# A change to a kernel

A Trainium2 kernel in Tile for eight cores. Each change is traced through the code before it is run; then its result is given, and at the end why.

## The inputs

From the reference program:

~~~python
kernel_name = 'mk_conv_preact_d1_conv_nchw8_9882b9'
_drawn_inputs = setup_float32
def setup_float32(seed: int = 0):
    np.random.seed(seed)
    _w = jnp.asarray
    def _rec_inputs():
        import jax
        import jax.numpy as jnp
        _gk = jax.random.key(0)
        x = -0.000125 + 0.9999 * jax.random.normal(jax.random.fold_in(_gk, 1), (32, 8, 256, 512), jnp.float32)
        return x
    x = _rec_inputs()
    def _L0_conv_setup():
        import jax, jax.numpy as jnp
        import numpy as np
        T, B, N, D = (32, 8, 256, 512)
        TAU = 2.0
        VTH = 1.0
        ALPHA = 4.0
        def _spike(v):
            s = jax.nn.sigmoid(ALPHA * v)
            return s + jax.lax.stop_gradient((v > 0).astype(v.dtype) - s)
        key = jax.random.key(0)
        k0, k1, k2 = jax.random.split(key, 3)
        scale = 1.0 / np.sqrt(D)
        return {'x': jax.random.normal(k0, (T, B, N, D), jnp.float32), 'tr_mx': jnp.zeros((B, N, D), jnp.float32), 'W_lif': jax.random.normal(k1, (D, D), jnp.float32) * scale, 'b_lif': jnp.zeros((D,), jnp.float32), 'W_rec': jax.random.normal(k2, (D, D), jnp.float32) * scale, 'b_rec': jnp.zeros((D,), jnp.float32)}
    _L0_conv_all = _L0_conv_setup()
    _L0_conv_in = {k: v for k, v in _L0_conv_all.items() if k in ('tr_mx', 'W_lif', 'b_lif', 'W_rec', 'b_rec', )}
    del _L0_conv_all
    return {
        "x": x,
        "L0_conv_tr_mx": _L0_conv_in["tr_mx"],
        "L0_conv_W_lif": _L0_conv_in["W_lif"],
        "L0_conv_b_lif": _L0_conv_in["b_lif"],
        "L0_conv_W_rec": _L0_conv_in["W_rec"],
        "L0_conv_b_rec": _L0_conv_in["b_rec"],
    }
def setup_float32(seed=0):
    import zlib
    import numpy as np
    out = dict(_drawn_inputs(seed))
    spreads = {'L0_conv_tr_mx': (0.0, 0.587), 'L0_conv_b_lif': (0.0, 0.1), 'L0_conv_b_rec': (0.0, 0.1)}
    factors = {}
    for name, (base, spread) in spreads.items():
        noise = np.random.default_rng([zlib.crc32(name.encode()), seed]).standard_normal(out[name].shape)
        drawn = base * np.exp(spread * noise) if base else spread * noise
        out[name] = jnp.asarray(drawn.astype(out[name].dtype))
    for name, factor in factors.items():
        out[name] = (out[name] * factor).astype(out[name].dtype)
    return out
def setup_inputs():
    return {k: jnp.asarray(v).astype(jnp.bfloat16) for k, v in setup_float32(0).items()}
~~~

## The kernel

This version passes the check below.

~~~python
import ml_dtypes
import numpy as np
from concourse import bass, mybir
from concourse.libnrt import (
    PhysicalAddress,
    get_dma_mask_from_physical,
    logical_to_physical_core_id,
)
A = mybir.AluOpType
AF = mybir.ActivationFunctionType
ET = mybir.EngineType
BF = mybir.dt.bfloat16
F32 = mybir.dt.float32
T, B, N, D = 32, 8, 256, 512
NARM = 256
RING = 5
BATCHES = [1, 1, 1, 1, 2, 2, 4, 4, 8, 8]
LOCAL = 4
def input_shard_spec():
    return {
        "x": (None, ("core_a", "core_b"), None, None),
        "L0_conv_tr_mx": (("core_a", "core_b", "hbm"), None, None),
    }
def _consts():
    c = np.zeros((128, 40), np.float32)
    c[:, 0:32] = 2.0 ** np.arange(32)[None, :]
    c[:, 32] = 1.0
    c[65, 33] = -1.0
    return c
def _constb():
    c = np.zeros((128, 384), np.float32)
    c[:, 0:128] = np.eye(128)
    c[:, [128 + 64, 128 + 65, 128 + 96]] = -1.0
    c[:, [256 + 0, 256 + 32]] = 1.0
    return c.astype(ml_dtypes.bfloat16)
def _sel():
    s = np.zeros((8, 8, 128), np.float32)
    for r in range(8):
        s[r, 2 * (r // 2) : 2 * (r // 2) + 2, :] = 1.0 / (2 * N * D)
    return s.reshape(64, 128)
def kernel(tc, ins, outs):
    nc = tc.nc
    x, out = ins["x"], outs[0]
    consts = nc.inline_tensor(_consts(), name="gn_consts")
    constb = nc.inline_tensor(_constb(), name="gn_constb")
    seld = nc.inline_tensor(_sel(), name="gn_sel")
    pid = nc.sync.partition_id()
    own = pid % 2
    batch_of, starts = {}, []
    t0 = 0
    for j, n in enumerate(BATCHES):
        starts.append(t0)
        for t in range(t0, t0 + n):
            batch_of[t] = j
        t0 += n
    with (
        tc.tile_pool(name="const", bufs=1) as cp,
        tc.tile_pool(name="work", bufs=2) as wp,
        tc.tile_pool(name="pst", bufs=1, space=bass.MemoryType.PSUM) as pst,
        tc.tile_pool(name="ps1", bufs=2, space=bass.MemoryType.PSUM) as ps1,
        tc.tile_pool(name="ps2", bufs=2, space=bass.MemoryType.PSUM) as ps2,
        tc.tile_pool(name="pss", bufs=1, space=bass.MemoryType.PSUM) as pss,
    ):
        ring = [cp.tile([128, 8, 2 * D], BF, name=f"ring{i}") for i in range(RING)]
        recvs = {j: cp.tile([8, 2 * n], F32, name=f"recv{j}") for j, n in enumerate(BATCHES) if starts[j] >= LOCAL}
        xs, xo = {}, {}
        cst = cp.tile([128, 40], F32, name="cst")
        onesn = cp.tile([128, 128], F32, name="onesn")
        half = cp.tile([128, 32], F32, name="half")
        cbf = cp.tile([128, 384], BF, name="cbf")
        sel = cp.tile([8, 128], F32, name="sel")
        wl = cp.tile([128, 4, D], BF, name="wl")
        wr = cp.tile([128, 4, D], BF, name="wr")
        bl = cp.tile([1, D], BF, name="bl")
        br = cp.tile([128, 2, D], BF, name="br")
        lst = cp.tile([128, D], BF, name="lst")
        warm = cp.tile([128, 512], BF, name="warm")
        ident = cbf[:, 0:128]
        def load_x(t):
            src = x[t, bass.ds(own, 1)].rearrange("o (p q) d -> p (o q d)", q=2)
            xs[t] = cp.tile([128, 2 * D], BF, name=f"x{t}", )
            nc.sync.dma_start(out=xs[t][:], in_=src)
        def load_other(t):
            src = x[t, bass.ds(1 - own, 1)].rearrange("o (p q) d -> p (o q d)", q=2)
            xo[t] = wp.tile([128, 2 * D], BF, name=f"xo{t}", tag="xo", bufs=4)
            nc.sync.dma_start(out=xo[t][:], in_=src)
        with (
            tc.collective(
                replica_groups=[list(range(8))],
                shared_outs=[r[:] for r in ring] + [r[:] for r in recvs.values()],
                sems=len(BATCHES) + 2 * RING + 1,
            ) as cc,
            tc.manual_schedule(),
        ):
            st_sems = cc.sems[: len(BATCHES)]
            arr_sems = cc.sems[len(BATCHES) : len(BATCHES) + RING]
            credits = cc.sems[len(BATCHES) + RING : len(BATCHES) + 2 * RING]
            told = cc.sems[-1]
            parts = {}
            negm, rstd, rs2, R = {}, {}, {}, {}
            def part(j, o=""):
                if (j, o) not in parts:
                    parts[j, o] = cp.tile([128, 2 * BATCHES[j]], F32, name=f"part{o}{j}")
                return parts[j, o]
            def add_up(t, src, o="", on_dve=False):
                j = batch_of[t]
                i = t - starts[j]
                p = part(j, o)[:, i : i + 1]
                if on_dve:
                    jd = wp.tile([128, 2 * D], BF, name="jd", bufs=1)
                    nc.vector.tensor_scalar(jd[:], src[:], 1.0, 0.0, op0=A.mult, op1=A.add, accum_out=p)
                else:
                    ja = wp.tile([128, 2 * D], BF, name="ja", bufs=1)
                    nc.scalar.activation(ja[:], src[:], AF.Identity, accum_out=p)
            def square_up(t, src, o=""):
                j = batch_of[t]
                n, i = BATCHES[j], t - starts[j]
                ja = wp.tile([128, 2 * D], BF, name="ja", bufs=1)
                nc.scalar.activation(ja[:], src[:], AF.Square, accum_out=part(j, o)[:, n + i : n + i + 1])
            def stats_send(j):
                n = BATCHES[j]
                loc = pss.tile([1, 2 * n], F32, name="loc", tag="st")
                nc.tensor.matmul(loc[:], cst[:, 32:33], part(j)[:], start=True, stop=True)
                mine = cp.tile([1, 2 * n], F32, name=f"mine{j}")
                nc.scalar.copy(mine[:], loc[:])
                inc = cc.remote_dma_broadcast_einops(
                    recvs[j][:], mine[:], remote_sem=st_sems[j], repeat="R p f -> S (R p) f"
                )
                cc.wait_inc(st_sems[j], inc, acquire=[recvs[j][:]])
            def stats_finish(j):
                n, s0 = BATCHES[j], starts[j]
                tot = pss.tile([128, 2 * n], F32, name="tot", tag="st")
                if s0 < LOCAL:
                    nc.tensor.matmul(tot[:], onesn[:], part(j)[:], start=True, stop=False)
                    nc.tensor.matmul(tot[:], onesn[:], part(j, "o")[:], start=False, stop=True)
                else:
                    nc.tensor.matmul(tot[:], sel[:], recvs[j][:], start=True, stop=True)
                ms = cp.tile([128, 2 * n], F32, name=f"ms{j}")
                m, e2 = ms[:, 0:n], ms[:, n : 2 * n]
                nm = cp.tile([128, n], F32, name=f"nm{j}")
                ve = cp.tile([128, n], F32, name=f"ve{j}")
                rd = cp.tile([128, n], F32, name=f"rd{j}")
                r2 = cp.tile([128, n], F32, name=f"r2{j}")
                sd = cp.tile([128, n], F32, name=f"sd{j}")
                rr = cp.tile([128, n], BF, name=f"rr{j}")
                for i in range(n):
                    t = s0 + i
                    negm[t] = nm[:, i : i + 1]
                    rstd[t] = rd[:, i : i + 1]
                    rs2[t] = r2[:, i : i + 1]
                    R[t] = rr[:, i : i + 1]
                nc.vector.tensor_copy(ms[:], tot[:])
                yield
                nc.vector.scalar_tensor_tensor(ve[:], m, -1.0, m, op0=A.mult, op1=A.mult)
                nc.vector.tensor_scalar(nm[:], m, -1.0, None, op0=A.mult)
                yield
                nc.vector.tensor_tensor(ve[:], ve[:], e2, op=A.add)
                nc.vector.tensor_copy(rr[64:128, :], ms[64:128, 0:n])
                yield
                nc.vector.tensor_scalar(ve[:], ve[:], 0.0, 1e-5, op0=A.max, op1=A.add)
                nc.vector.tensor_tensor(rr[96:128, :], ms[96:128, 0:n], rr[96:128, :], op=A.subtract)
                nc.gpsimd.tensor_tensor(rd[:], ve[:], half[:, 0:n], op=A.pow)
                yield
                nc.vector.tensor_tensor(sd[:], ve[:], rd[:], op=A.mult)
                nc.vector.tensor_tensor(r2[:], rd[:], cst[:, s0 : s0 + n], op=A.mult)
                yield
                nc.vector.tensor_copy(rr[0:64, :], sd[0:64, :])
                yield
                nc.vector.tensor_tensor(rr[32:64, :], sd[32:64, :], rr[32:64, :], op=A.subtract)
            pending = []
            def small(k=1):
                for _ in range(k):
                    while pending:
                        try:
                            next(pending[0])
                            break
                        except StopIteration:
                            pending.pop(0)
            xT, xm, p1, g = {}, {}, {}, {}
            state = {}
            def transposed(src):
                pt = pst.tile([128, 4, 256], BF, name="pt")
                for k in range(4):
                    for q in range(2):
                        nc.tensor.transpose(
                            pt[:, k, q * 128 : (q + 1) * 128], src[:, q * D + k * 128 : q * D + (k + 1) * 128], ident
                        )
                return pt
            def first(t):
                pt = transposed(xs[t])
                xT[t] = wp.tile([128, 4, 256], BF, name="xT", bufs=3)
                if t == 0:
                    nc.vector.tensor_scalar(
                        xT[t][:], pt[:], 1.0, 0.0, op0=A.mult, op1=A.add, accum_out=part(0)[:, 0:1]
                    )
                elif t < LOCAL:
                    nc.scalar.activation(xT[t][:], pt[:], AF.Identity, accum_out=part(batch_of[t])[:, 0:1])
                else:
                    nc.scalar.activation(xT[t][:], pt[:], AF.Copy)
            def center(t):
                xm[t] = wp.tile([128, 4, 256], BF, name="xm")
                nc.scalar.activation(xm[t][:], xT[t][:], AF.Identity, bias=negm[t])
            def shifted(t):
                nc.gpsimd.tensor_tensor(xs[t][:], xs[t][:], br[:].rearrange("p q d -> p (q d)"), op=A.add)
            def product_raw(t):
                p1[t] = ps1.tile([128, 4, 256], F32, name="p1")
                for e in range(4):
                    for k in range(4):
                        nc.tensor.matmul(
                            p1[t][:, e, :],
                            wl[:, k, e * 128 : (e + 1) * 128],
                            xT[t][:, k, :],
                            start=(k == 0 and e % 2 == 0),
                            stop=False,
                        )
            def product_bias(t):
                for e in range(4):
                    nc.tensor.matmul(
                        p1[t][:, e, :],
                        lst[:, e * 128 : (e + 1) * 128],
                        R[t].broadcast_to([128, 256]),
                        start=False,
                        stop=(e % 2 == 1),
                    )
            def charge(t):
                Y = wp.tile([128, 4, 256], F32, name="Y", bufs=1)
                nc.vector.scalar_tensor_tensor(Y[:], p1[t][:], rs2[t], state["u"][:], op0=A.mult, op1=A.add)
                state["Y"] = Y
            def gate(t):
                g[t] = wp.tile([128, 4, 256], BF, name="g")
                nc.vector.scalar_tensor_tensor(
                    g[t][:], state["Y"][:], float(2.0 ** (t + 1)), xm[t][:], op0=A.is_le, op1=A.mult
                )
            def reset(t):
                u = wp.tile([128, 4, 256], F32, name="u")
                nc.vector.scalar_tensor_tensor(
                    u[:], state["Y"][:], float(2.0 ** (t + 1)), state["Y"][:], op0=A.is_le, op1=A.mult
                )
                state["u"] = u
            p2s = {}
            def second(t):
                for q in range(2):
                    p2 = ps2.tile([128, D], F32, name="p2")
                    for k in range(4):
                        nc.tensor.matmul(
                            p2[:], g[t][:, k, q * 128 : (q + 1) * 128], wr[:, k, :], start=(k == 0), stop=(k == 3)
                        )
                    p2s[t, q] = p2
            def final(t, q):
                nc.vector.scalar_tensor_tensor(
                    ring[t % RING][:, 0, q * D : (q + 1) * D],
                    p2s.pop((t, q))[:],
                    rstd[t],
                    xs[t][:, q * D : (q + 1) * D],
                    op0=A.mult,
                    op1=A.add,
                )
            def phys(lg, r, par):
                return PhysicalAddress.from_phys(logical_to_physical_core_id(lg - lg % 8 + r, par, trn_type="TRN2"))
            def engines_for(me, peers):
                masks = {i: get_dma_mask_from_physical(me.phys, peers[i].phys) for i in range(1, 8)}
                engs = {}
                for i in sorted(masks, key=lambda i: bin(masks[i]).count("1")):
                    engs[i] = next(e for e in range(16) if masks[i] >> e & 1 and e not in engs.values())
                return engs
            def ship(t):
                s, nxt = t % RING, (t + 1) % RING
                slot = ring[s]
                for arm in tc.SwitchCoreId([ET.Pool], n=NARM):
                    lg, par = arm.logical, arm.node_id_4 & 1
                    r = lg % 8
                    peers = [phys(lg, i, par) for i in range(8)]
                    if r != 0:
                        mask = get_dma_mask_from_physical(arm.pa.phys, peers[0].phys)
                        if t >= RING:
                            cc.wait_inc(credits[s], 1, block_collective=True)
                        cc.remote_dma(
                            slot[:, r, :],
                            slot[:, 0, :],
                            remote_sem=arr_sems[s],
                            pid=peers[0].pnc,
                            routing_id=peers[0].rid,
                            dma_engine_mask=mask,
                        )
                    else:
                        if t == 0:
                            cc.wait_entry_barrier(synchronizes=[slot[:]])
                        if RING <= t + 1 < T:
                            engs = engines_for(arm.pa, peers)
                            cc.remote_sem_update(
                                credits[nxt],
                                pid=peers[1].pnc,
                                routing_id=peers[1].rid,
                                dma_engine_mask=1 << engs[1],
                                release=[ring[nxt][:]],
                                local_sem=told,
                            )
                            cc.remote_dma_fused(
                                [
                                    bass.RemoteDMATransfer(
                                        dma_engine_mask=1 << engs[i],
                                        srcs=[],
                                        dsts=[
                                            bass.Dst(None, rid=peers[i].rid, pnc=peers[i].pnc, write_sem=credits[nxt].sem)
                                        ],
                                        alu_op=bass.HOSTGEN_ALU_COPY,
                                    )
                                    for i in range(2, 8)
                                ],
                                local_sem=told,
                            )
                        if t == T - 1:
                            cc.wait_inc(told, 7 * (T - RING), block_collective=True)
                        tot = sum(bin(get_dma_mask_from_physical(p.phys, peers[0].phys)).count("1") for p in peers[1:])
                        cc.wait_inc(arr_sems[s], tot, acquire=[slot[:]])
            def store(t):
                with tc.If(pid == 0):
                    nc.sync.dma_start(out=out[t].rearrange("b (p q) d -> p b (q d)", q=2), in_=ring[t % RING][:])
            nc.vector.memset(warm[:], 0.0)
            nc.vector.memset(onesn[:], 1.0 / (2 * N * D))
            nc.vector.memset(half[:], -0.5)
            mem = cp.tile([128, 2 * D], BF, name="mem")
            nc.scalar.dma_start(out=cbf[:], in_=constb[:, :])
            nc.scalar.dma_start(out=wl[:], in_=ins["L0_conv_W_lif"][:, :].rearrange("(k p) e -> p k e", p=128))
            nc.scalar.dma_start(out=bl[:], in_=ins["L0_conv_b_lif"][:].rearrange("(o d) -> o d", o=1))
            nc.scalar.activation(warm[:, 0:8], warm[:, 0:8], AF.Square)
            load_x(0)
            load_other(0)
            nc.gpsimd.dma_start(out=cst[:], in_=consts[:, :])
            load_x(1)
            load_other(1)
            nc.sync.dma_start(out=mem[:], in_=ins["L0_conv_tr_mx"][0].rearrange("(p q) d -> p (q d)", q=2))
            load_x(2)
            load_other(2)
            nc.sync.dma_start(out=wr[:], in_=ins["L0_conv_W_rec"][:, :].rearrange("(k p) e -> p k e", p=128))
            nc.gpsimd.dma_start(
                out=br[:],
                in_=ins["L0_conv_b_rec"][:].rearrange("(o q d) -> o q d", o=1, q=1).broadcast_to([128, 2, D]),
            )
            nc.sync.dma_start(out=sel[:], in_=seld[bass.ds(pid * 8, 8), :])
            load_x(3)
            load_other(3)
            for t in range(4, T):
                load_x(t)
            wps = ps2.tile([128, D], F32, name="p2")
            for i in range(8):
                nc.tensor.matmul(wps[:], warm[:, 0:128], warm[:], start=True, stop=True)
            first(0)
            square_up(0, xs[0])
            add_up(0, xo[0], "o", True)
            square_up(0, xo[0], "o")
            rows = ps2.tile([128, D], F32, name="p2")
            for k in range(4):
                nc.tensor.matmul(rows[:], cbf[:, 128:256], wl[:, k, :], start=(k == 0), stop=False)
            nc.tensor.matmul(rows[:], cbf[0:1, 256:384], bl[:], start=False, stop=True)
            rowh = wp.tile([128, D], BF, name="rowh", bufs=1)
            nc.scalar.copy(rowh[:], rows[:])
            nc.vector.scalar_tensor_tensor(lst[:], rowh[:], cst[:, 33:34], rows[:], op0=A.mult, op1=A.add)
            product_raw(0)
            fin = stats_finish(0)
            for _ in fin:
                pass
            memt = transposed(mem)
            u0 = wp.tile([128, 4, 256], F32, name="u")
            nc.scalar.activation(u0[:], memt[:], AF.Copy)
            state["u"] = u0
            center(0)
            product_bias(0)
            shifted(0)
            add_up(1, xo[1], "o", True)
            first(1)
            square_up(1, xs[1])
            square_up(1, xo[1], "o")
            done = LOCAL
            def ahead(k):
                nonlocal done
                for _ in range(k):
                    if done < T:
                        add_up(done, xs[done])
                        square_up(done, xs[done])
                        done += 1
                        if done == T or batch_of[done] != batch_of[done - 1]:
                            stats_send(batch_of[done - 1])
            def ship_out(t):
                ship(t)
                store(t)
            for t in range(T):
                late = t < LOCAL
                charge(t)
                if late:
                    product_raw(t + 1)
                    first(t + 2)
                    if t + 2 < LOCAL:
                        square_up(t + 2, xs[t + 2])
                        square_up(t + 2, xo[t + 2], "o")
                    if t > 0:
                        final(t - 1, 1)
                        ship_out(t - 1)
                    gate(t)
                    if starts[batch_of[t + 1]] == t + 1:
                        pending.append(stats_finish(batch_of[t + 1]))
                        small()
                    second(t)
                    reset(t)
                    small()
                    if t + 2 < LOCAL:
                        add_up(t + 2, xo[t + 2], "o", True)
                    small(2)
                    final(t, 0)
                    small(9)
                    product_bias(t + 1)
                    center(t + 1)
                    shifted(t + 1)
                    ahead(1 if t < 2 else 2)
                    continue
                if t + 2 < T:
                    j = batch_of[t + 2]
                    if starts[j] == t + 2:
                        pending.append(stats_finish(j))
                        small()
                    first(t + 2)
                if t > 0:
                    final(t - 1, 1)
                    ship_out(t - 1)
                small()
                gate(t)
                small()
                if t + 1 < T:
                    center(t + 1)
                    shifted(t + 1)
                    product_raw(t + 1)
                    product_bias(t + 1)
                second(t)
                reset(t)
                small()
                final(t, 0)
                small(9)
                ahead(2 if t % 2 else 1)
            final(T - 1, 1)
            ship_out(T - 1)
~~~

## The check

Each version is built for the chip and then run in the instruction-level simulator with its race detector on. The run must end, and the outputs must be finite and agree with the reference within bounds. A version can fail by a data race, a semaphore race, a deadlock, NaN or inf, wrong values, a read of memory that it has not written, or a refusal by the build. The simulator fills memory that was never written with NaN and refuses most reads of bytes that still belong to an earlier tile. Tile gives a tile its slot at its first write; tiles of one tag take their slots in the order in which the code first writes them, while other ready work may be reordered; a deadlock over slots is found when the kernel is built.

## Change 1, to the kernel above

~~~diff
--- before.py
+++ after.py
@@ -14,8 +14,10 @@
 T, B, N, D = 32, 8, 256, 512
 NARM = 256
 RING = 5
+EARLY = 12
 BATCHES = [1, 1, 1, 1, 2, 2, 4, 4, 8, 8]
 LOCAL = 4
+SUMMED = 6
 def input_shard_spec():
     return {
         "x": (None, ("core_a", "core_b"), None, None),
@@ -76,9 +78,11 @@
         lst = cp.tile([128, D], BF, name="lst")
         warm = cp.tile([128, 512], BF, name="warm")
         ident = cbf[:, 0:128]
-        def load_x(t):
+        def load_x(t, paced=False):
             src = x[t, bass.ds(own, 1)].rearrange("o (p q) d -> p (o q d)", q=2)
-            xs[t] = cp.tile([128, 2 * D], BF, name=f"x{t}", )
+            xs[t] = cp.tile([128, 2 * D], BF, name=f"x{t}")
+            if paced:
+                nc.gpsimd.memset(xs[t][0:1, 0:2], 0.0)
             nc.sync.dma_start(out=xs[t][:], in_=src)
         def load_other(t):
             src = x[t, bass.ds(1 - own, 1)].rearrange("o (p q) d -> p (o q d)", q=2)
@@ -188,13 +192,16 @@
                 return pt
             def first(t):
                 pt = transposed(xs[t])
-                xT[t] = wp.tile([128, 4, 256], BF, name="xT", bufs=3)
+                xT[t] = wp.tile([128, 4, 256], BF, name="xT", bufs=5)
                 if t == 0:
                     nc.vector.tensor_scalar(
                         xT[t][:], pt[:], 1.0, 0.0, op0=A.mult, op1=A.add, accum_out=part(0)[:, 0:1]
                     )
-                elif t < LOCAL:
-                    nc.scalar.activation(xT[t][:], pt[:], AF.Identity, accum_out=part(batch_of[t])[:, 0:1])
+                elif t < SUMMED:
+                    i = t - starts[batch_of[t]]
+                    nc.scalar.activation(
+                        xT[t][:], pt[:], AF.Identity, accum_out=part(batch_of[t])[:, i : i + 1]
+                    )
                 else:
                     nc.scalar.activation(xT[t][:], pt[:], AF.Copy)
             def center(t):
@@ -202,9 +209,10 @@
                 nc.scalar.activation(xm[t][:], xT[t][:], AF.Identity, bias=negm[t])
             def shifted(t):
                 nc.gpsimd.tensor_tensor(xs[t][:], xs[t][:], br[:].rearrange("p q d -> p (q d)"), op=A.add)
-            def product_raw(t):
-                p1[t] = ps1.tile([128, 4, 256], F32, name="p1")
-                for e in range(4):
+            def product_raw(t, part=range(4)):
+                if t not in p1:
+                    p1[t] = ps1.tile([128, 4, 256], F32, name="p1")
+                for e in part:
                     for k in range(4):
                         nc.tensor.matmul(
                             p1[t][:, e, :],
@@ -319,68 +327,87 @@
             nc.vector.memset(warm[:], 0.0)
             nc.vector.memset(onesn[:], 1.0 / (2 * N * D))
             nc.vector.memset(half[:], -0.5)
+            wact = cp.tile([128, 8], F32, name="wact")
+            nc.vector.memset(wact[:], 0.0)
             mem = cp.tile([128, 2 * D], BF, name="mem")
             nc.scalar.dma_start(out=cbf[:], in_=constb[:, :])
             nc.scalar.dma_start(out=wl[:], in_=ins["L0_conv_W_lif"][:, :].rearrange("(k p) e -> p k e", p=128))
             nc.scalar.dma_start(out=bl[:], in_=ins["L0_conv_b_lif"][:].rearrange("(o d) -> o d", o=1))
-            nc.scalar.activation(warm[:, 0:8], warm[:, 0:8], AF.Square)
+            nc.scalar.activation(wact[:], wact[:], AF.Square)
             load_x(0)
             load_other(0)
             nc.gpsimd.dma_start(out=cst[:], in_=consts[:, :])
+            nc.sync.dma_start(out=mem[:], in_=ins["L0_conv_tr_mx"][0].rearrange("(p q) d -> p (q d)", q=2))
             load_x(1)
             load_other(1)
-            nc.sync.dma_start(out=mem[:], in_=ins["L0_conv_tr_mx"][0].rearrange("(p q) d -> p (q d)", q=2))
             load_x(2)
             load_other(2)
             nc.sync.dma_start(out=wr[:], in_=ins["L0_conv_W_rec"][:, :].rearrange("(k p) e -> p k e", p=128))
-            nc.gpsimd.dma_start(
+            nc.sync.dma_start(
                 out=br[:],
                 in_=ins["L0_conv_b_rec"][:].rearrange("(o q d) -> o q d", o=1, q=1).broadcast_to([128, 2, D]),
             )
             nc.sync.dma_start(out=sel[:], in_=seld[bass.ds(pid * 8, 8), :])
             load_x(3)
             load_other(3)
-            for t in range(4, T):
+            for t in range(4, EARLY):
                 load_x(t)
             wps = ps2.tile([128, D], F32, name="p2")
-            for i in range(8):
+            for i in range(9):
                 nc.tensor.matmul(wps[:], warm[:, 0:128], warm[:], start=True, stop=True)
+            rows = ps2.tile([128, D], F32, name="p2")
+            for k in range(4):
+                nc.tensor.matmul(rows[:], cbf[:, 128:256], wl[:, k, :], start=(k == 0), stop=False)
+            nc.tensor.matmul(rows[:], cbf[0:1, 256:384], bl[:], start=False, stop=True)
             first(0)
             square_up(0, xs[0])
             add_up(0, xo[0], "o", True)
             square_up(0, xo[0], "o")
-            rows = ps2.tile([128, D], F32, name="p2")
-            for k in range(4):
-                nc.tensor.matmul(rows[:], cbf[:, 128:256], wl[:, k, :], start=(k == 0), stop=False)
-            nc.tensor.matmul(rows[:], cbf[0:1, 256:384], bl[:], start=False, stop=True)
+            product_raw(0, range(2))
+            memt = transposed(mem)
+            u0 = wp.tile([128, 4, 256], F32, name="u")
+            nc.vector.tensor_copy(u0[:], memt[:])
+            state["u"] = u0
+            fin = stats_finish(0)
+            for _ in range(4):
+                next(fin)
+            product_raw(0, range(2, 4))
             rowh = wp.tile([128, D], BF, name="rowh", bufs=1)
             nc.scalar.copy(rowh[:], rows[:])
             nc.vector.scalar_tensor_tensor(lst[:], rowh[:], cst[:, 33:34], rows[:], op0=A.mult, op1=A.add)
-            product_raw(0)
-            fin = stats_finish(0)
             for _ in fin:
                 pass
-            memt = transposed(mem)
-            u0 = wp.tile([128, 4, 256], F32, name="u")
-            nc.scalar.activation(u0[:], memt[:], AF.Copy)
-            state["u"] = u0
             center(0)
+            shifted(0)
+            first(1)
             product_bias(0)
-            shifted(0)
-            add_up(1, xo[1], "o", True)
-            first(1)
             square_up(1, xs[1])
             square_up(1, xo[1], "o")
+            add_up(1, xo[1], "o", True)
             done = LOCAL
+            loaded = EARLY
+            to_send = []
             def ahead(k):
                 nonlocal done
                 for _ in range(k):
                     if done < T:
-                        add_up(done, xs[done])
+                        if done < SUMMED:
+                            first(done)
+                        else:
+                            add_up(done, xs[done])
                         square_up(done, xs[done])
                         done += 1
                         if done == T or batch_of[done] != batch_of[done - 1]:
-                            stats_send(batch_of[done - 1])
+                            to_send.append(batch_of[done - 1])
+            def send_ready():
+                while to_send:
+                    stats_send(to_send.pop(0))
+            def paced(k):
+                nonlocal loaded
+                for _ in range(k):
+                    if loaded < T:
+                        load_x(loaded, True)
+                        loaded += 1
             def ship_out(t):
                 ship(t)
                 store(t)
@@ -389,28 +416,29 @@
                 charge(t)
                 if late:
                     product_raw(t + 1)
-                    first(t + 2)
+                    if t + 2 >= SUMMED or t + 2 < LOCAL:
+                        first(t + 2)
                     if t + 2 < LOCAL:
                         square_up(t + 2, xs[t + 2])
                         square_up(t + 2, xo[t + 2], "o")
-                    if t > 0:
-                        final(t - 1, 1)
-                        ship_out(t - 1)
+                    send_ready()
                     gate(t)
+                    reset(t)
                     if starts[batch_of[t + 1]] == t + 1:
                         pending.append(stats_finish(batch_of[t + 1]))
                         small()
                     second(t)
-                    reset(t)
-                    small()
+                    small(3)
+                    final(t, 0)
                     if t + 2 < LOCAL:
                         add_up(t + 2, xo[t + 2], "o", True)
-                    small(2)
-                    final(t, 0)
                     small(9)
                     product_bias(t + 1)
+                    final(t, 1)
                     center(t + 1)
+                    ship_out(t)
                     shifted(t + 1)
+                    paced(2)
                     ahead(1 if t < 2 else 2)
                     continue
                 if t + 2 < T:
@@ -418,8 +446,9 @@
                     if starts[j] == t + 2:
                         pending.append(stats_finish(j))
                         small()
-                    first(t + 2)
-                if t > 0:
+                    if t + 2 >= SUMMED:
+                        first(t + 2)
+                if t > LOCAL:
                     final(t - 1, 1)
                     ship_out(t - 1)
                 small()
@@ -431,10 +460,12 @@
                     product_raw(t + 1)
                     product_bias(t + 1)
                 second(t)
+                send_ready()
                 reset(t)
                 small()
                 final(t, 0)
                 small(9)
+                paced(2)
                 ahead(2 if t % 2 else 1)
             final(T - 1, 1)
             ship_out(T - 1)
~~~

### Trace

**Step 1. The diff, in order.**
- New constants `EARLY = 12` and `SUMMED = 6`.
- `load_x` gains `paced`: a Pool memset of two elements of `xs[t]` before the DMA.
- Tag `xT` goes from 3 to 5 buffers. `first` for t = 4, 5 sums into column i of `part(4)`.
- `product_raw` can build its product by halves (PSUM tag `p1`, two banks per tile).
- New tile `wact`. `mem` is loaded earlier, `br` moves to the SP queue, and only x0..x11 load up front.
- The prologue is reordered: `rows` first, `u0` by VectorE, `stats_finish(0)` stepped in two parts.
- `ahead` calls `first` for 4 and 5 and queues batches in `to_send`. `send_ready` does the sends.
- The late loop runs `final(t, 1)` and `ship_out(t)` in the same trip, and `reset` sooner.
- The main loop skips `first(t + 2)` below 6, starts `final(t - 1, 1)` at t > 4, and adds `send_ready()` after `second(t)` and `paced(2)`.

**Step 2. SBUF space.** Ring 81920, x tiles 65536. Other large constants: 160+512+128+768+512+4096+4096+1024+2048+1024+1024+2048 = 17440. Work: xo 8192, jd 2048, ja 2048, xT 10240, xm 4096, Y 4096, g 4096, u 8192, rowh 1024 = 44032. The subtotal is 208928. Small tiles, padded to 32 bytes: recvs 256, part 384+128, mine 256, ms 384, six others of 320 = 1920, wact 32, giving 3360. The total is 212288 against 208 KiB = 212992. It fits on this count by 704 bytes, and the Trainium skill's SBUF page gives that limit only as approximate. PSUM stays 1+4+2+1 = 8 banks.

**Step 3. Slots of `xT`.** First writes run 0, 1, 2 (t=0), 4 (`ahead` at t=0), 3 (t=1), 5 (`ahead` at t=1), 6 (t=4), 7 (t=5), 8 (t=6). With five slots, 5 takes the slot of 0, whose last reader `center(0)` is in the prologue. Tile 6 takes 1 (`center(1)` at t=0), 7 takes 2 (`center(2)` at t=1), and 8 takes 3 (`center(3)` at t=2). Every last reader precedes the new writer.

**Step 4. `first(4)` and `first(5)`.** Do they read unshifted data? `shifted(4)` comes at t=3 and `shifted(5)` at t=4; both firsts are at t=0 and t=1. Columns are i = 0 and 1 of `part(4)`, four columns wide, and `square_up` fills 2 and 3. The transposed tile splits the sum over partitions differently, but the `cst[:, 32:33]` matmul adds all partitions.

**Step 5. Prologue.** `rows` uses `cbf`, `wl`, `bl`, all loaded above it. `product_raw(0, range(2))` opens one bank with `start` at e=0, and the second call opens the other at e=2; each start clears its own bank only. `pt` of x0 is read by VectorE before the transposes of `mem` reuse the bank. VectorE reads bf16 PSUM and writes fp32 SBUF for `u0`, which is legal. `lst` is written before `product_bias(0)`. The Square accumulators of batch 0 precede `stats_finish(0)` in code.

**Step 6. `p2` and `final`.** At t=0..3 both halves are consumed in the same trip. At t=4 `if t > LOCAL` skips `final(3, 1)`, already done. At t=5 `final(4, 1)` runs before `second(5)`. Each output is shipped once, in order 0..31, so arrival and credit counts do not change.

**Step 7. Paced loads.** `paced(2)` loads 12,13 at t=0, through 22,23 at t=5. `ahead` uses 12 at t=5. The memset and the DMA overlap in one tile, so Tile orders them. Data is present before use.

**Step 8. The deferred sends: is each batch sent before `stats_finish` reads its `recvs`?** Starts are 0,1,2,3,4,6,8,12,16,24. The old `ahead` called `stats_send` on the spot; now the batch waits for the next `send_ready()`.
- t=0: `ahead(1)`, done 5. t=1: `ahead(1)`, done 6, batch 4 queued.
- t=2: batch 4 sent; `ahead(2)` does 6, 7, batch 5 queued.
- t=3: batch 5 sent before `stats_finish(4)` starts, whose batch went at t=2. `ahead(2)` does 8, 9, done 10.
- t=4: `stats_finish(5)` starts, sent at t=3, fine. `send_ready` finds nothing. `ahead(1)` does 10, done 11.
- t=5: `send_ready` finds nothing. Then `ahead(2)` does 11, so done = 12 and batch 6 is queued; then 12, done 13.
- t=6: t + 2 = 8 = `starts[6]`, so `pending.append(stats_finish(6))` and `small()` run at the top. `send_ready()` stands only after `second(6)`.

So batch 6 is finished before it is sent, in code order.

**Step 9. Does an older generator in `pending` hold that first step back?** `stats_finish(5)` entered at t=4 and got one `small()`, three more, then `small(9)`; it has six yields and ends there. `pending` is empty at t=6, so `small()` enters `stats_finish(6)`. Before its first yield it issues `nc.tensor.matmul(tot[:], sel[:], recvs[j][:], start=True, stop=True)` and `nc.vector.tensor_copy(ms[:], tot[:])`.

**Step 10. Who writes `recvs[6]` before this?** Only `remote_dma_broadcast_einops(recvs[j][:], ...)` writes it, inside `stats_send(6)`, and `cc.wait_inc(st_sems[j], inc, acquire=[recvs[j][:]])` is there too. Both come later in the code. The matmul has no earlier send into `recvs[6]` to depend on and no acquire before it. The tile was made once, with no memset. The matmul thus reads bytes that were never written. A peer's broadcast could also land during the read, a possible race; the unwritten read needs no such timing, since this core's queue order puts its own send later and one of the eight rows comes from that send.

**Step 11. Later batches, briefly.** Batch 7 (12..15) is complete when done reaches 16: t=6 gives 14, t=7 gives 16, queued at the end of t=7 and sent at t=8; its finish is at t=10. Batch 6 is the only tight one up to there.

**Step 12. Weighing.** Slots, banks and prologue close. The certain fault is the matmul at t=6 that reads `recvs6` ahead of its only writer. NaN in `tot` could only follow from it, and a race with peers' writes needs a peer's send, which each peer too has later in its code than this read, so both rank after it. The forecast is failure by a read of memory never written.

Verdict before the run: it reads memory that it has not written, or goes out of bounds (chance of passing: 4 in 100).

### Result

The version read memory that it had not written, or went out of bounds.

~~~text
concourse.bass_interp.WorkerFailure: Worker process crashed during simulation: 1 (exit code 1), 2 (exit code 1), 3 (exit code 1), 4 (exit code 1), 5 (exit code 1), 6 (exit code 1), 7 (exit code 1), 8 (exit code 1)
Worker 1 raised RuntimeError: Attempt to read data for sbuf tensor recv6_121 (id: 13) accessed memory that's uninitialized
(The other workers' errors are in this exception's `raised`, and on stderr.)
~~~

## Trying a fix

Step 10 found it: `recv6` in worker 1's message is `recvs[6]`, read at t=6 before its send. Batch 8 repeats the slip: queued at t=13, finished at the top of t=14. Calling `send_ready()` before `pending.append(stats_finish(j))` cures both and keeps sends deferred.

~~~diff
--- before.py
+++ after.py
@@ -445,4 +445,5 @@
                     j = batch_of[t + 2]
                     if starts[j] == t + 2:
+                        send_ready()
                         pending.append(stats_finish(j))
                         small()
~~~

The broadcast and its acquire now stand before the matmul that reads `recvs[6]` or `recvs[8]`. The other batches are already sent in earlier trips. No tile is added; `loc` and `tot` still alternate in the one `st` slot. The two moved sends precede `ship_out(5)` and `ship_out(13)`, as in the kernel before the change, so no new credit cycle is expected. The remaining risk is a fault in the reordered code that the early stop hid. Chance of passing: 87 in 100.

The patched version passed the check.

The run confirms that with `send_ready()` ahead of `pending.append(stats_finish(j))` the read of unwritten memory is gone; the patched version was not run on a chip. The patch cures the fault. It gives up the place of two sends after `second(t)`: batches 6 and 8 now go out right after `charge(t)`. Batch 8's late send follows from the counts, since no run tested it alone.

## Why change 1 failed

A buffer that the cores' sends fill must have its send, and the acquire on it, ahead of the read in the code: `acquire=[recvs[j][:]]` holds this core's later reads and writes of that buffer, not earlier ones. Before the change `ahead` called `stats_send` itself, so a batch was sent in the trip that completed it, ahead of its `stats_finish`.

A chip would be harmed too: the code lets the statistics of x8 to x11, and by the same order x16 to x23, be taken from stale SBUF.

The trace in hindsight. Steps 8 to 10 decided it, and the message confirms the buffer that they named. Step 11 stopped at batch 7 and so did not reach batch 8. The results leave step 2's narrow 704 bytes settled for building, since the simulator ran. The possible race of peers' pushes with the early read is not shown by the first run; in the patched version each send and its acquire come before the read in code.

To carry over. When a send is moved from where its data is completed to a later queue flush, tabulate for every batch the trip of completion, flush and first read, and check the flush comes before the read, through the last batch.
